# A change to a kernel

A Trainium2 kernel in raw Bass. Each change is traced through the code before it is run; then its result is given, and at the end why.

## The inputs

From the reference program:

~~~python
kernel_name = 'mk_rec_standalone_d1_rec_r8_f9ca40'
~~~

The reference program's inputs, by name, type and shape:

~~~text
r_user_idx: int32 [512]
r_context_idx: int32 [512, 3]
L0_rec_edge_index: int32 [2, 200000]
L0_rec_user_emb: float32 [12500, 32]
L0_rec_service_emb: float32 [6250, 32]
L0_rec_W1: float32 [32, 32]
L0_rec_b1: float32 [32]
L0_rec_W2: float32 [32, 32]
L0_rec_b2: float32 [32]
L0_rec_fc_W: float32 [128, 6250]
L0_rec_fc_b: float32 [6250]
~~~

## The kernel

This version passes the check below. Parts that the changes do not touch are left out, as marked.

~~~python
import concourse.bass as bass
from concourse import mybir
from contextlib import ExitStack
F32 = mybir.dt.float32
F16 = mybir.dt.float16
BF16 = mybir.dt.bfloat16
FP8 = mybir.dt.float8e4
I32 = mybir.dt.int32
I16 = mybir.dt.int16
U8 = mybir.dt.uint8
U16 = mybir.dt.uint16
U32 = mybir.dt.uint32
# ... lines 13 to 15 left out
P = 128
D = 32
D3 = 3 * D
N = 6250
NH = -(-N // P)
# ... lines 21 to 23 left out
E = 200000
EC = E // P
ET = E - EC * P
USED = EC + 1
JH = -(-USED // P)
T = JH * P
BATCH = 512
BB = BATCH // P
CTX = 3
USERS = 12500
BANK = 512
PLO = 7
LEVELS = 16
SUBC = 1 << (LEVELS - PLO)
# ... lines 38 to 43 stand in the diff
MULT = 4
LOW, HIGH, HW = 64, 100, 25
ROWS = 128
BCOL = 130
NBATCH = USED // BCOL
BUFS = 3
BMAX = USED - (NBATCH - 1) * BCOL
UNITS = 8
WORDS = HW
GC = 4
SIZES = [1, 2, 2] + [GC] * 11
NG = len(SIZES)
# ... lines 56 to 65 left out
ONE_BITS = 0x3F800000
# ... lines 67 to 72 left out
GT = -(-USED // U) * U
TURNS_G = GT // U
def float_of_bits(bits):
    import numpy as np
    return float(np.array([bits], np.int32).view(np.float32)[0])
def sort_plan():
    plan, domain = [], "T"
    for level in range(1, LEVELS + 1):
        for bit in range(level - 1, -1, -1):
            d = "T" if bit < PLO else "J"
            if d != domain:
                plan.append(("turn", level, domain))
                domain = d
            plan.append(("stage", level, bit, bit == level - 1 and level > 1, d))
    return plan
def batch_cols(n):
    return n * BCOL, (n + 1) * BCOL if n < NBATCH - 1 else USED
# ... lines 90 to 100 left out
def scale_of(g):
    return 2.0 ** (86 - (first_chunk(g) >> 23 - K_DCH))
# ... lines 103 to 116 left out
def gcn_kernel(nc, user_idx, context_idx, edge_index, user_emb, service_emb,
# ... lines 118 to 121 left out
    ordered = nc.dram_tensor("ordered_keys", (T * P, 1), F32).ap()
    flag_table = nc.dram_tensor("flag_table", (P, 3), F32).ap()
    PLAN = sort_plan()
    CHUNKS = [(c, min(BANK, T - c)) for c in range(0, T, BANK)]
    NQ = len(CHUNKS)
    NCH = [(c, min(BANK, N - c)) for c in range(0, N, BANK)]
    ZC = [(c, min(16, NH - c)) for c in range(0, NH, 16)]
    ctx = ExitStack()
    with ctx:
        def sem(name):
            return ctx.enter_context(nc.semaphore(name))
# ... lines 133 to 146 left out
        chan_i = sb("chan_i", [P, PLO], I32)
        bit_i = sb("bit_i", [P, PLO], I32)
        guard_i = sb("guard_i", [P, 1], I32)
        unit_key = sb("unit_key", [P, NH], F32)
        sign = sb("sign", [P, PLO], F32)
        half2 = sb("half2", [P, 2], F32)
        base2 = sb("base2", [P, NQ2], F32)
        dch_i = sb("dch_i", [P, NH], I32)
        row_i = sb("row_i", [P, 1], I32)
        low_key = sb("low_key", [P, NH], F32)
        step_i = sb("step_i", [P, NH], I32)
        wide_i = sb("wide_i", [P, NH], I32)
# ... lines 159 to 161 left out
        zero_row = sb("zero_row", [1, BANK], BF16)
# ... lines 163 to 170 left out
        sums_s = sb("sums_s", [P, NS * ROWS], F32)
        flag_row = sums_s[0:1, 0:3 * P]
        column_diff = sb("column_diff", [ROWS, NS, HIGH - 2], F32)
# ... lines 174 to 177 left out
        window = sb("window", [P, NQ2, NH], I32)
        flags = sb("flags", [P, 3], F32)
        bad = sb("bad", [1, 1], I32)
# ... lines 181 to 184 left out
        uidx = sb("uidx", [P, BB], I32)
        cidx = sb("cidx", [P, BB, CTX], I32)
        idx_f = sb("idx_f", [P, BB * (CTX + 1)], F32)
        neg_f = sb("neg_f", [P, BB * (CTX + 1)], F32)
        ucl = sb("ucl", [P, BB], I32)
        ccl = sb("ccl", [P, BB * CTX], I32)
        feat = sb("feat", [P, BB, P], F32)
        ARENA = 181888
        arena = sb("arena", [P, ARENA], U8)
        def at(offset, size, dt):
            return arena[:, offset:offset + size].bitcast(dt)
        ADJ0 = 2 * OH_HALF
        adj_at = [ADJ0 + k * SLOT_BYTES for k in range(SLOTS)] + [0, SLOT_BYTES]
        adj8 = [at(o, SLOT_BYTES, FP8).rearrange("p (m c two) -> p m c two", c=P, two=2) for o in adj_at]
        adj16 = [at(o, SLOT_BYTES, U16) for o in adj_at[:SLOTS]]
        src32 = [at(h * OH_HALF, OH_SIDE, I32) for h in range(2)]
        src8 = [at(h * OH_HALF, OH_SIDE, FP8).rearrange("p (n c) -> p n c", c=P) for h in range(2)]
        dst32 = [at(h * OH_HALF + OH_SIDE, OH_SIDE, I32).rearrange("p (k i n) -> p i k n", k=4, i=8) for h in range(2)]
# ... lines 203 to 211 left out
        code = at(o, NT * 4, I32)
        o += NT * 4
        mid_i, top_i, one_i, place_i, mid_d, top_d = (at(o + k * NT * 4, NT * 4, I32) for k in range(6))
# ... lines 215 to 225 left out
        X0_AT = ARENA - NH * D * 4
        X0 = at(X0_AT, NH * D * 4, F32).rearrange("p (h f) -> p h f", f=D)
        assert PARTS0 + 2 * PART_B <= X0_AT
        TB = T * 4
        SAME0 = adj_at[2]
        same = at(SAME0, JH * (P - MULT) * 4, F32).rearrange("p (j t) -> p j t", t=P - MULT)
        follow = at(SAME0 + TB, JH * MULT * 4, F32).rearrange("p (j k) -> p j k", k=MULT)
        same2 = at(SAME0 + TB + JH * MULT * 4, JH * MULT * 4, F32).rearrange("p (j k) -> p j k", k=MULT)
        KEYS0 = -(-(SAME0 + TB + 2 * JH * MULT * 4) // 64) * 64
        keys = [at(KEYS0 + k * TB, TB, F32) for k in range(2)]
        FREE = KEYS0 + 2 * TB
        assert FREE <= SAME0 + SLOT_BYTES
        bit4 = at(0, 4 * TB, U32).rearrange("p (k n) -> p k n", k=4)
        o = 4 * TB
        HIGH4_B = 4 * USED * 2
        high4 = at(o, HIGH4_B, BF16).rearrange("p (j n) -> p j n", j=4)
# ... lines 242 to 258 stand in the diff
        def wide3(k):
            return wide(k).rearrange("p (h f) -> p h f", f=D)
        g_lo, g_hi, g_src = wide(0), wide(1), wide(2).bitcast(I32)
        g_int = [wide(k).bitcast(I32) for k in (3, 4)]
        g_hi_wide, g_x, g_y = wide3(5), wide3(6), wide3(7)
        g_spread = [wide3(8), wide3(9)]
        o = 10 * GT * 4
        g_oh = [at(o + k * P * 4, P * 4, F32) for k in range(2)]
        o += 2 * P * 4
        g_rows = [at(o + k * D * 4, D * 4, F32) for k in range(U)]
        o += U * D * 4
        g_stage = at(o, U * 4, I32)
        o += U * 4
        g_zero = arena[0:1, o:o + BANK * 4].bitcast(F32)
        E0 = ADJ0 + SLOTS * SLOT_BYTES
        OUT_W = [2 * BANK] * 5 + [N - 10 * BANK]
        OUT_AT = [sum(OUT_W[:k]) for k in range(len(OUT_W))]
        RES_B = max(OUT_W) * 4
        res = at(E0, 4 * RES_B, F32).rearrange("p (k n) -> p k n", k=4)
        featT = at(E0 + 4 * RES_B, BATCH * 4, F32)
        xt = at(E0 + 4 * RES_B + BATCH * 4, 4 * GC * D * 4, F32).rearrange("p (k h f) -> p k h f", k=4, f=D)
        pp = [ctx.enter_context(nc.psum_tensor(f"pp{k}", [P, 2 * BANK], F32)) for k in range(3)]
        psY = ctx.enter_context(nc.psum_tensor("psY", [P, BANK], F32))
        psX = ctx.enter_context(nc.psum_tensor("psX", [P, BANK], F32))
        ps = [pp[k // 2][:, k % 2 * BANK:(k % 2 + 1) * BANK] for k in range(4)]
# ... lines 284 to 289 stand in the diff
        counted, sums_set, glue_in, glue_out, root_in, root_out, dis_ready, windows = map(sem, ("counted", "sums_set", "glue_in", "glue_out", "root_in", "root_out", "dis_ready", "windows"))
        rest_ready, part_out, clamped, users_in = map(sem, ("rest_ready", "part_out", "clamped", "users_in"))
        ordered_out, follow_in, flags_set, flags_sum, bad_set = map(sem, ("ordered_out", "follow_in", "flags_set", "flags_sum", "bad_set"))
        gat = [sem(f"gat{k}") for k in range(RING)]
        low_set = sem("low_set")
        clipped, masked, picked, fields, made1, hot_ready = map(sem, ("clipped", "masked", "picked", "fields", "made1", "hot_ready"))
        filled, evicted, y_done, y_set, x_set, x_turned, x_copied, z_done, x_done = map(sem, ("filled", "evicted", "y_done", "y_set", "x_set", "x_turned", "x_copied", "z_done", "x_done"))
        blocks_zero, octal_set, w1_turned, w1_copied, w1_done, w1_set = map(sem, ("blocks_zero", "octal_set", "w1_turned", "w1_copied", "w1_done", "w1_set"))
        spilled = [sem(f"spilled{k}") for k in range(SLOTS)]
        loaded = [sem(f"loaded{k}") for k in range(5)]
        y2_done, y2_read, table_ready = map(sem, ("y2_done", "y2_read", "table_ready"))
        table_out = [sem(f"table_out{k}") for k in range(4)]
        rows_in = [sem(f"rows_in{b}") for b in range(BB)]
        feat_T, feat_copied, fc_mm, fc_read = map(sem, ("feat_T", "feat_copied", "fc_mm", "fc_read"))
        stored = [sem(f"stored{k}") for k in range(4)]
        g_edges, g_set, g_parted, g_x_ready, g_table, g_staged, g_stage_free = map(sem, ("g_edges", "g_set", "g_parted", "g_x_ready", "g_table", "g_staged", "g_stage_free"))
        g_slot_free, g_spread_ready, g_mm, g_summed, g_x_set, g_turned, g_added, g_turn, g_wide = map(sem, ("g_slot_free", "g_spread_ready", "g_mm", "g_summed", "g_x_set", "g_turned", "g_added", "g_turn", "g_wide"))
        g_copied, g_z, g_chain = map(sem, ("g_copied", "g_z", "g_chain"))
        g_rows_in = [sem(f"g_rows_in{k}") for k in range(U)]
        def walk(on_stage, on_turn):
            stages = turns = 0
            for n, step in enumerate(PLAN):
                if step[0] == "stage":
                    on_stage(step, n % 2, stages, turns)
                    stages += 1
                else:
                    on_turn(step, n % 2, stages, turns)
                    turns += 1
            return stages, turns
        skip = lambda *a: None
        STAGES, TURNS = walk(skip, skip)
        sorted_rows = keys[len(PLAN) % 2]
# ... lines 322 to 327 stand in the diff
            end = TURN_STAGES[HIST_END] + turn_weight * HIST_END
            return min(total, -(-total * (stages + turn_weight * turns) // end))
        def units_by(stages, turns):
            return share_of(NBATCH * UNITS, 3, stages, turns)
        def words_by(stages, turns):
            return share_of(NBATCH * WORDS, 2, stages, turns)
        AHEAD = 7
        tiles_by = []
        for k in range(DONE_TURN + 1):
            early = TURN_STAGES[k] - AHEAD
            n = sum(t <= early for t in TURN_STAGES[:k])
            ready = min(units_by(early, n) // UNITS, words_by(early, max(n - 1, 0)) // WORDS)
            fit = tiles_by[-1] + 15 * (TURN_STAGES[k] - TURN_STAGES[k - 1]) + 20 if k else 14 * AHEAD
            tiles_by.append(min(fit, batch_cols(ready - 1)[1] if ready else 0))
        assert tiles_by[-1] == USED
        for k in range(DONE_TURN + 1):
            n = max(-(-units_by(TURN_STAGES[k], k + 1) // UNITS), -(-words_by(TURN_STAGES[k], k) // WORDS)) - 1
            assert n < BUFS or tiles_by[k] >= batch_cols(n - BUFS)[1], (k, n)
# ... lines 346 to 348 left out
        KEPT = [g % SLOTS for g in ORDER[:SLOTS]] + [3, 4]
        place2 = [KEPT[i % 5] for i in range(NG)]
        NSPILL = NG - 3
        def adj_tile(slot, n):
            return adj8[slot][:, n // 2, :, n % 2]
        def write_out(eng, mine):
            out_v = out.rearrange("(p b) n -> p b n", b=BB)
            for n in range(mine, BB * len(OUT_W), 2):
                b, j = divmod(n, len(OUT_W))
                eng.wait_ge(fc_read, b * len(NCH) + sum(1 for c, w in NCH if c < OUT_AT[j] + OUT_W[j]))
                eng.dma_start(out_v[:, b, OUT_AT[j]:OUT_AT[j] + OUT_W[j]], res[:, n % 4, 0:OUT_W[j]]).then_inc(stored[n % 4], 16)
# ... lines 360 to 369 stand in the diff
            for k in range(GC):
                sp.dma_start(W1b[k * D:(k + 1) * D, k * D:(k + 1) * D], W1).then_inc(weights_in, 16)
                sp.dma_start(W2b[k * D:(k + 1) * D, k * D:(k + 1) * D], W2).then_inc(weights_in, 16)
            sp.dma_start(bias[:, 0, :], b1[None, :].to_broadcast((P, D))).then_inc(weights_in, 16)
            sp.dma_start(bias[:, 1, :], b2[None, :].to_broadcast((P, D))).then_inc(weights_in, 16)
            sp.dma_start(uidx[:], user_idx.rearrange("(p b) -> p b", p=P)).then_inc(heads_in, 16)
            sp.dma_start(cidx[:], context_idx.rearrange("(p b) c -> p b c", p=P)).then_inc(heads_in, 16)
            sp.wait_ge(sorted_to, STAGES + 1)
            for a, b in ((0, 7), (7, JH)):
                sp.dma_start(ordered[a * P * P:b * P * P, :].rearrange("(j q t) o -> q j (t o)", q=P, t=P), rows[:, a:b, :]).then_inc(ordered_out, 16)
            sp.wait_ge(ordered_out, 32)
# ... lines 381 to 407 left out
            with sp.Else():
                sp.wait_ge(g_set, 1)
                for row, tile in ((1, g_int[0]), (0, g_src)):
                    sp.dma_start(tile[:, 0:EC], edge_index[row, 0:EC * P].rearrange("(p t) -> p t", p=P)).then_inc(g_edges, 16)
                    sp.dma_start(tile[0:ET, EC:EC + 1], edge_index[row, EC * P:E].rearrange("(p t) -> p t", t=1)).then_inc(g_edges, 16)
# ... lines 413 to 423 left out
        def _(pool):
# ... lines 425 to 428 left out
            iota(chan_i[:], [[0, PLO]], 0, 1)
# ... lines 430 to 433 left out
            pool.wait_ge(sorted_to, 2)
            for pad in cols_pad:
                ins = nc.gpsimd.memset(pad, 0)
# ... lines 437 to 463 left out
                        pool.wait_ge(g_staged, i + (1 + layer * TURNS_G))
                        for j in range(U):
                            pool.wait_ge(g_slot_free, i * U + (j + 1 + layer * GT))
                            pool.sem_inc(g_turn, 1)
                            nc.gpsimd.indirect_dma_start(g_rows[j], None, messages,
                                bass.IndirectOffsetOnAxis(ap=g_stage[:, j:j + 1], axis=0)).then_inc(g_rows_in[j], 16)
            for k in range(4):
                pool.wait_ge(table_out[k], 16 * len(range(k, NG, 4)))
            for b in range(BB):
                for c in range(CTX):
                    nc.gpsimd.indirect_dma_start(feat[:, b, D * (c + 1):D * (c + 2)], None, table,
# ... lines 475 to 481 stand in the diff
                act.wait_ge(w1_turned, r + 1)
                nc.scalar.copy(X_T[:, 0:w * P], pp[2][:, 0:w * P]).then_inc(w1_copied, 1)
                act.wait_ge(w1_done, r + 1)
                nc.scalar.copy(X0[:, 4 * GC * r:4 * GC * r + c // D, :].rearrange("p h f -> p (h f)"), pp[2][:, BANK:BANK + c]).then_inc(w1_set, 1)
            act.wait_ge(codes_set, 1)
            for j in range(4):
                ins = nc.scalar.activation(high4[:, j, :], high_i[:, 0:USED], ACT.Identity, bias=neg_place[:, j:j + 1])
            ins.then_inc(places_set, 1)
            act.wait_ge(places_set, 1)
            issued = [0]
            def steps(upto):
                while issued[0] < upto:
                    n, u = divmod(issued[0], WORDS)
                    c0, c1 = batch_cols(n)
                    if u == 0 and n >= BUFS:
                        act.wait_ge(batch_used, n - BUFS + 1)
                    ins = nc.scalar.activation(cols8[n % BUFS][:, 4 * u:4 * u + 4, 0:c1 - c0], high4[:, :, c0:c1], ACT.Sign,
                                               bias=neg_word[:, u:u + 1], saturate=False)
                    if u == WORDS - 1:
                        ins.then_inc(steps_ready, 1)
                    issued[0] += 1
            def on_turn(step, cur, stages, turns):
                steps(words_by(stages, turns))
# ... lines 505 to 513 stand in the diff
                                                   scale=sign[:, level - PLO:level - PLO + 1])
                    else:
                        for b in range(w // P):
                            s = -1.0 if ((c // P + b) // (half // P)) % 2 else 1.0
                            ins = nc.scalar.mul(dst[:, c + b * P:c + (b + 1) * P], ps[q][:, b * P:(b + 1) * P], s)
                    ins.then_inc(moved, 1)
                if turns == DONE_TURN:
                    act.wait_ge(counted, 1)
                    nc.scalar.copy(sums_s[:], psY[:, 0:NS * ROWS]).then_inc(sums_set, 1)
                    act.wait_ge(root_in, 1)
                    nc.scalar.activation(dis[:], tmp49[:], ACT.Sqrt).then_inc(root_out, 1)
            walk(skip, on_turn)
# ... lines 526 to 582 left out
            with act.If(is_bad == 0):
                for i, g in enumerate(ORDER):
# ... lines 585 to 587 left out
                    act.wait_ge(g_table, 16 * (layer + 1))
                    with act.Fori(0, TURNS_G) as i:
                        act.wait_ge(g_stage_free, i + (1 + layer * TURNS_G))
                        nc.scalar.copy(g_stage, g_src[:, bass.ds(i * U, U)]).then_inc(g_staged, 1)
                for g in range(NG):
                    write_table(g, g)
            write_out(act, 1)
        @block.vector
        def _(dve):
            n_chain = [0]
            def link(ins):
                n_chain[0] += 1
# ... lines 600 to 608 stand in the diff
                V.tensor_scalar(bit_i[:, q:q + 1], chan_i[:, q:q + 1], q, 1, ALU.arith_shift_right, ALU.bitwise_and)
            V.tensor_scalar(neg_word[:], iota_lo[:, 0:HW], -4.0, 0.5, ALU.mult, ALU.add)
            V.tensor_scalar(neg_place[:], iota_lo[:, 0:4], -1.0, None, ALU.mult)
            link(V.tensor_scalar(diff[:], iota_lo[:], chan[:], None, ALU.subtract))
            V.tensor_scalar(ident[:], diff[:], 0.0, None, ALU.is_equal)
            V.tensor_scalar(guard_i[:], bit_i[:, 0:1], 31, GUARD, ALU.logical_shift_left, ALU.bitwise_or)
            link(V.tensor_scalar(sign[:], bit_i[:], -2.0, 1.0, ALU.mult, ALU.add))
            def late_constants():
                V.tensor_scalar(identb[:], diff[:], 0.0, UNIT, ALU.is_equal, ALU.mult)
                dve.wait_ge(weights_in, 16 * (2 * GC + 2))
                V.tensor_scalar(W2b[:], W2b[:], 1 / UNIT, None, ALU.mult)
                V.tensor_scalar(above[:], diff[:], 0.0, None, ALU.is_gt)
# ... lines 621 to 623 left out
                V.tensor_scalar(row_i[:, 0:1], chan_i[:, 0:1], 63, K_BLK, ALU.bitwise_and, ALU.logical_shift_left)
                V.tensor_scalar(step_i[:], dch_i[:], 23 - K_DCH, None, ALU.arith_shift_right)
                link(V.tensor_scalar(dch_i[:], dch_i[:], K_DCH, None, ALU.logical_shift_left))
                V.tensor_scalar(dch_i[:], dch_i[:], GUARD, None, ALU.bitwise_or)
                V.tensor_scalar(wide_i[:], step_i[:], 1.0, 54.0, ALU.mult, ALU.add)
                V.tensor_copy(prefix[:, 0:64], above[:, 0:64])
                V.tensor_scalar(prefix[:, 64:P], above[:, 64:P], half2[:, 1:2], None, ALU.mult)
                for q in range(NQ2):
                    V.tensor_scalar(base2[:, q:q + 1], half2[:, 1:2], float(SUBC * P), float(q * 2 * SUBC * P), ALU.mult, ALU.add)
                link(V.memset(flags[:], 0.0))
                V.tensor_scalar(unit_key[:].bitcast(I32), wide_i[:], 23, None, ALU.logical_shift_left)
                V.tensor_tensor(low_key[:].bitcast(I32), dch_i[:], row_i[:, 0:1].to_broadcast((P, NH)), ALU.bitwise_or)
                V.tensor_tensor(prefix[:], prefix[:], same_block[:], ALU.subtract)
# ... lines 637 to 662 stand in the diff
            def histogram(upto):
                while issued[0] < upto:
                    n, u = divmod(issued[0], UNITS)
                    c0, c1 = batch_cols(n)
                    if u == 0 and n >= BUFS:
                        dve.wait_ge(batch_used, n - BUFS + 1)
                    if u == 0 and n == BUFS - 1:
                        dve.wait_ge(w1_set, 4)
                    ins = V.tensor_scalar(rows32[n % BUFS][:, u, :, 0:c1 - c0], bit4[:, :, c0:c1].bitcast(I32), abs(6 - u), TWOS,
                                          ALU.logical_shift_left if u <= 6 else ALU.arith_shift_right, ALU.bitwise_and)
                    if u == UNITS - 1:
                        ins.then_inc(words_ready, 1)
                    issued[0] += 1
            def exchange(o_low, o_high, low, high, turned_sign):
                if turned_sign:
                    V.scalar_tensor_tensor(out=o_low, in0=high, scalar=-1.0, in1=low, op0=ALU.mult, op1=ALU.min)
                    return V.scalar_tensor_tensor(out=o_high, in0=high, scalar=-1.0, in1=low, op0=ALU.mult, op1=ALU.max)
                V.tensor_tensor(o_low, low, high, ALU.min)
                return V.tensor_tensor(o_high, low, high, ALU.max)
            def clamp_indices():
                dve.wait_ge(heads_in, 32)
                for lo, cnt, src, dst, size in ((0, BB, uidx[:], ucl[:], USERS), (BB, BB * CTX, cidx[:].rearrange("p b c -> p (b c)"), ccl[:], N)):
                    f, g = idx_f[:, lo:lo + cnt], neg_f[:, lo:lo + cnt]
                    link(V.tensor_copy(f, src))
                    link(V.tensor_scalar(g, f, 0.0, float(size), ALU.is_lt, ALU.mult))
                    link(V.tensor_tensor(f, f, g, ALU.add))
                    link(V.tensor_scalar(f, f, 0.0, float(size - 1), ALU.max, ALU.min))
                    link(V.tensor_copy(dst, f))
                dve.sem_inc(clamped, 1)
            def glue_matrices():
# ... lines 693 to 696 left out
                link(V.tensor_scalar(to_block[:, 1, :], ident[:], half2[:, 1:2], 0.25, ALU.mult, ALU.mult))
                link(V.tensor_tensor(next_less[:], ident[:, 0:HIGH - 2], next_less[:], ALU.subtract))
            def glue(part):
                if part == 0:
                    dve.wait_ge(glue_out, 1)
                    V.tensor_copy(column_diff[:].rearrange("p s b -> p (s b)"), psX[0:ROWS, 0:NS * (HIGH - 2)]).then_inc(glue_in, 1)
                elif part == 1:
                    dve.wait_ge(glue_out, 2)
                    link(V.tensor_scalar(deg[:], psX[:, 0:NH], 1.0, None, ALU.add))
# ... lines 706 to 708 left out
                elif part == 2:
                    dve.wait_ge(glue_out, 3)
                    link(V.tensor_scalar(once[:], psX[:, 192:192 + NH], float(P), None, ALU.is_gt))
                    V.tensor_reduce(flags[:, 0:1], once[:], axis=AX.X, op=ALU.max)
                    V.tensor_copy(row_sum[:], psX[0:NH, 50:50 + 2 * NQ2].rearrange("p (s o) -> p s o", o=1).to_broadcast((NH, 2 * NQ2, 64))).then_inc(glue_in, 1)
                elif part == 3:
                    dve.wait_ge(glue_out, 4)
                    V.tensor_tensor(window[:], psX[:, 64:64 + 64 * NQ2].rearrange("p (q c) -> p q c", c=64)[:, :, 0:NH],
                                    base2[:].rearrange("p (q o) -> p q o", o=1).to_broadcast((P, NQ2, NH)), ALU.add).then_inc(windows, 1)
                    dve.wait_ge(root_out, 1)
                    link(V.tensor_tensor(step49[:], dis[:], dis[:], ALU.mult))
                    link(V.tensor_tensor(step49[:], step49[:], deg[:], ALU.mult))
                    link(V.tensor_scalar(step49[:], step49[:], -0.5, 1.5, ALU.mult, ALU.add))
                    V.tensor_tensor(dis[:], dis[:], step49[:], ALU.mult).then_inc(dis_ready, 1)
            GLUE_AT = {TURN_STAGES[DONE_TURN] + d: part for part, d in enumerate((2, 4, 6, 8))}
            def on_stage(step, cur, stages, turns):
                histogram(units_by(stages, turns))
                if stages in GLUE_AT:
                    glue(GLUE_AT[stages])
                _, level, bit, mirror, domain = step
                s, t = keys[cur], keys[1 - cur]
                dve.wait_ge(sorted_to, stages + 1)
                h = 1 << (bit if domain == "T" else bit - PLO)
# ... lines 732 to 766 stand in the diff
                if turns == HIST_END:
                    late_constants()
                if turns == HIST_END + 1:
                    glue_matrices()
                    clamp_indices()
                if turns == LAST_TURN:
                    V.tensor_copy(same_bf[:], same_block[:, 0:NH])
                    dve.wait_ge(batch_used, NBATCH)
                    V.memset(follow, 0.0)
                    dve.wait_ge(w1_set, 4)
                    dve.wait_ge(dis_ready, 1)
                    V.scalar_tensor_tensor(out=X0, in0=X0, scalar=1 / UNIT, in1=dis_w(0, NH), op0=ALU.mult, op1=ALU.mult).then_inc(rest_ready, 1)
            walk(on_stage, on_turn)
# ... lines 780 to 782 left out
            def flag_rows():
                link(V.tensor_tensor(same, rows[:, :, MULT:P], rows[:, :, 0:P - MULT], ALU.is_equal))
                V.scalar_tensor_tensor(out=same, in0=rows[:, :, MULT:P], scalar=pad, in1=same, op0=ALU.is_lt, op1=ALU.mult,
                                       accum_out=flags[:, 1:2]).then_inc(flags_set, 1)
            def flag_ends():
                dve.wait_ge(follow_in, 16 * JH)
                link(V.tensor_tensor(same2, rows[:, :, P - MULT:P], follow, ALU.is_equal))
                V.scalar_tensor_tensor(out=same2, in0=follow, scalar=pad, in1=same2, op0=ALU.is_lt, op1=ALU.mult,
                                       accum_out=flags[:, 2:3]).then_inc(flags_set, 1)
            less_part(1)
            dve.wait_ge(sorted_to, STAGES + 1)
            flag_rows()
            less_part(2)
            def group_masks(g):
                w = chunks_of(g)
                k0, _ = ring_at(g, 0)
# ... lines 799 to 801 left out
                V.tensor_scalar(mk16[:, k0:k0 + w, :, :].rearrange("p k q t -> p (k q t)"), gath[:, k0:k0 + w, :, :].rearrange("p k q t -> p (k q t)"),
                                0.0, 32768.0, ALU.max, ALU.min).then_inc(masked, 1)
            def group_fields(g):
# ... lines 805 to 811 left out
                mid, top, one, place, mid2, top2 = (t[:, 0:nt] for t in (mid_i, top_i, one_i, place_i, mid_d, top_d))
                V.tensor_scalar(mid, m, 18, 7, ALU.arith_shift_right, ALU.bitwise_and)
                V.tensor_scalar(one, m, 10, 3 << 26, ALU.logical_shift_left, ALU.bitwise_and)
                V.tensor_scalar(top, m, 21, 3, ALU.arith_shift_right, ALU.bitwise_and)
                V.tensor_scalar(place, m, 3, 3 << 26, ALU.logical_shift_left, ALU.bitwise_and)
                link(V.tensor_scalar(mid2, m, 2, 7 << 23, ALU.arith_shift_right, ALU.bitwise_and))
                V.tensor_scalar(top2, m, 28, 7, ALU.arith_shift_right, ALU.bitwise_and)
                V.scalar_tensor_tensor(out=place, in0=place, scalar=float(ONE_BITS), in1=mid2, op0=ALU.add, op1=ALU.add)
                V.tensor_copy(mid_16[:, 0:nt, :], mid.rearrange("p (n o) -> p n o", o=1).to_broadcast((P, nt, 2)))
                for k in range(2):
                    ins = V.tensor_scalar(one[:, k::2], one[:, k::2], ONE8[k], None, ALU.bitwise_or)
                link(ins)
                V.tensor_tensor(octets[:, 0:nt, :].rearrange("p n (w k) -> p n w k", k=2), octal[:, 0:nt, :].rearrange("p n (w k) -> p n w k", k=2),
                                mid_16[:, 0:nt, :].rearrange("p n (o k) -> p n o k", o=1).to_broadcast((P, nt, 4, 2)), ALU.is_equal)
                for v in range(4):
                    V.scalar_tensor_tensor(out=quads[:, v, 0:nt], in0=top, scalar=float(v), in1=one.bitcast(F32), op0=ALU.is_equal, op1=ALU.mult)
                for v in range(4):
                    ins = V.scalar_tensor_tensor(out=bit32[:, v, 0:nt], in0=top2, scalar=float(v + 2), in1=place.bitcast(F32), op0=ALU.is_equal, op1=ALU.mult)
                ins.then_inc(made1, 1)
            def one_hots(g, h):
# ... lines 832 to 841 left out
                for i in range(8):
                    ins = V.tensor_scalar(dst32[h][:, i, :, 0:n], bit32[:, :, a:b].bitcast(I32), abs(6 - i), TWOS,
                                          ALU.logical_shift_left if i <= 6 else ALU.arith_shift_right, ALU.bitwise_and)
# ... lines 845 to 847 left out
            def nodes_one(x, g, joined):
                c, w = first_chunk(g), chunks_of(g)
                joined(V.tensor_tensor(x, x, dis_w(c, w), ALU.mult))
                joined(V.tensor_tensor(x, x, bias[:, 0:1, :].to_broadcast((P, w, D)), ALU.add))
                return V.scalar_tensor_tensor(out=x, in0=x, scalar=0.0, in1=dis_w(c, w), op0=ALU.max, op1=ALU.mult)
            def post_sum(g):
# ... lines 854 to 856 left out
                link(V.tensor_reduce(x, thirds_of(y_s[:, g % 2, :], w), axis=AX.X, op=ALU.add))
                nodes_one(x, g, link).then_inc(x_set, 1)
# ... lines 859 to 865 left out
            def post_split(g):
                dve.wait_ge(z_done, g + 1)
                split_z(g, link, xs[:, g % 2, 0:chunks_of(g), :]).then_inc(x_done, 1)
            def set_bad():
                dve.wait_ge(flags_sum, 32)
                link(V.tensor_reduce(worst[:], flag_row, axis=AX.X, op=ALU.max))
# ... lines 872 to 899 left out
            def to_table(i, g, x, joined):
                w = chunks_of(g)
                joined(V.tensor_tensor(x, x, dis_w(first_chunk(g), w), ALU.mult))
                V.tensor_tensor(x, x, bias[:, 1:2, :].to_broadcast((P, w, D)), ALU.add).then_inc(table_ready, 1)
            with dve.If(is_bad == 0):
                for i, g in enumerate(ORDER):
# ... lines 906 to 909 left out
                    V.tensor_reduce(x, thirds_of(pp[i % 3], chunks_of(g)), axis=AX.X, op=ALU.add).then_inc(y2_read, 1)
                    dve.wait_ge(y2_read, i + 1)
                    to_table(i, g, x, link)
            with dve.Else():
                V.memset(g_zero, 0.0)
                V.memset(g_src[:, EC:GT], 0)
                V.memset(g_int[0][:, EC:GT], -P).then_inc(g_set, 1)
                dve.wait_ge(g_edges, 64)
                dve.wait_ge(g_set, 1)
                for k, (shift, mask, o) in enumerate(((0, P - 1, g_lo), (PLO, -1, g_hi))):
                    if k:
                        dve.wait_ge(g_parted, 2 * k)
                    V.tensor_scalar(g_int[1], g_int[0], shift, mask, ALU.arith_shift_right, ALU.bitwise_and).then_inc(g_parted, 1)
# ... lines 923 to 931 left out
                for layer in range(2):
                    p = parts[layer]
                    V.tensor_tensor(g_x, p[:, :, 1, :], p[:, :, 2, :], ALU.add).then_inc(g_added, 1)
                    dve.wait_ge(g_added, layer + 1)
                    joined(V.tensor_tensor(g_x, g_x, p[:, :, 0, :], ALU.add))
# ... lines 937 to 949 left out
                    for k, (c, w) in enumerate(ZC):
                        ins = V.tensor_tensor(g_y[:, c:c + w, :], ps[k][:, 0:w * D].rearrange("p (h f) -> p h f", f=D), g_x[:, c:c + w, :], ALU.add)
# ... lines 952 to 975 left out
            for b in range(BB):
                for c, w in NCH:
# ... lines 978 to 984 left out
                    V.tensor_tensor(res[:, u % 4, c - OUT_AT[j]:c - OUT_AT[j] + w], bank(n)[:, 0:w], fcb[:, c:c + w], ALU.add).then_inc(fc_read, 1)
                    n += 1
        @block.tensor
        def _(pe):
            MM = nc.tensor.matmul
            pe.wait_ge(sorted_to, 1)
# ... lines 991 to 993 left out
            for r in range(4):
# ... lines 995 to 1005 left out
                for j in mine:
                    w = min(GC, NH - j * GC) * D
                    ins = MM(pp[2][:, BANK + (j - 4 * r) * P:BANK + (j - 4 * r) * P + w], X_T[0:w, (j - 4 * r) * P:(j - 4 * r + 1) * P],
# ... lines 1009 to 1011 left out
            def count_tiles(upto):
                for t in range(counted_to[0], upto):
                    n = min(t // BCOL, NBATCH - 1)
                    c0, c1 = batch_cols(n)
                    i = t - c0
                    if i == 0:
                        if n == 0:
                            pe.wait_ge(pads_zero, 1)
                        pe.wait_ge(words_ready, n + 1)
                        pe.wait_ge(steps_ready, n + 1)
                    s = t // SUBC
                    ins = MM(psY[:, ROWS * s:ROWS * (s + 1)], cols8[n % BUFS][:, :, i], rows8[n % BUFS][:, :, i, :], start=False, stop=False)
                    if t == c1 - 1:
                        ins.then_inc(batch_used, 1)
                counted_to[0] = max(counted_to[0], upto)
            def on_turn(step, cur, stages, turns):
                src = keys[cur]
                if turns <= DONE_TURN:
# ... lines 1030 to 1042 stand in the diff
                if turns == DONE_TURN:
                    pe.wait_ge(sums_set, 1)
                    for s in range(NS):
                        ins = MM(psX[0:ROWS, (HIGH - 2) * s:(HIGH - 2) * (s + 1)], sums_s[:, ROWS * s:ROWS * (s + 1)], next_less[:], start=True, stop=True)
                    ins.then_inc(glue_out, 1)
                    pe.wait_ge(glue_in, 1)
                    halves = column_diff[:].rearrange("p s (c k) -> p s k c", k=2)
                    for s in range(NS):
                        for k in range(2):
                            MM(psX[:, 0:NH], to_low[0:ROWS, k, :], halves[:, s, k, :], start=(s == 0 and k == 0), stop=(s == NS - 1 and k == 1))
                    for q in range(NQ2):
                        for h in range(2):
# ... lines 1055 to 1072 left out
            walk(skip, on_turn)
# ... lines 1074 to 1156 left out
            with pe.If(is_bad == 0):
                for i, g in enumerate(ORDER):
# ... lines 1159 to 1173 left out
            with pe.Else():
# ... lines 1175 to 1177 left out
                for layer in range(2):
# ... lines 1179 to 1183 left out
                    for k, (c, w) in enumerate(ZC):
                        MM(ps[k][:, 0:w * D], g_zero[:, 0:P], g_zero[:, 0:w * D], start=True, stop=False)
                    with pe.Fori(0, TURNS_G) as i:
                        for j in range(U):
                            pe.wait_ge(g_spread_ready, i * U + (j + 1 + layer * GT))
                            for k, (c, w) in enumerate(ZC):
                                ins = MM(ps[k][:, 0:w * D], g_oh[j % 2], g_spread[j % 2][:, c:c + w, :].rearrange("p h f -> p (h f)"), start=False, stop=False)
                            ins.then_inc(g_mm, 1)
                    for k, (c, w) in enumerate(ZC):
# ... lines 1193 to 1220 left out
def kernel(**inputs):
# ... lines 1222 to 1227 left out
    for name in _INS:
        a = _np.ascontiguousarray(inputs[name])
        arrays[f"in_{name}_dram"] = a
        args.append(nc.dram_tensor(f"in_{name}_dram", a.shape, _mybir.dt.from_np(a.dtype), kind="ExternalInput").ap())
    args.append(nc.dram_tensor("out_dram", (BATCH, N), _mybir.dt.float32, kind="ExternalOutput").ap())
# ... lines 1233 to 1235 left out
~~~

## The check

Each version is built for the chip and then run in the instruction-level simulator with its race detector on. The run must end, and the outputs must be finite and agree with the reference within bounds. A version can fail by a data race, a semaphore race, a deadlock, NaN or inf, wrong values, a read of memory that it has not written, or a refusal by the build. The simulator fills memory that was never written with NaN and refuses most reads of bytes that still belong to an earlier tile. The race detector takes semaphore waits and drains, with what follows from them, as order. Queue order serves between TensorE's matmuls and transposes, except in the row-tile case below; on another engine it does not order a compute instruction's write after an earlier compute instruction's read, whatever the distance. It also counts as data races, when nothing orders them, two engines on one PSUM bank and 32-partition quadrant, reads included; two matmuls from different row tiles of one tiling mode into one bank and quadrant; and two Pool instructions in which different Q7 cores both read or both write the same 16 partitions, the cores being counted from each operand's start partition. A wait on an engine's compute instruction covers its earlier compute instructions. Most reads of SBUF or PSUM bytes last written under another tensor's name are refused, padding included.

## Change 1, to the kernel above

~~~diff
--- before.py
+++ after.py
@@ -38,6 +38,11 @@
 NS = -(-T // SUBC)
 NQ2 = NS // 2
 FRONT = 2 * SUBC
+MAIN = USED // P * P
+SIDE = EC - MAIN
+WIDE = USED + P
+SHORT = 12
+assert NS == 4 and T - MAIN == P and USED - MAIN <= 1 << SHORT - PLO
 GUARD = 1 << 29
 K_DCH, K_BLK, K_DST = 21, 15, 7
 PAD_KEY = GUARD | 63 << K_DCH | 63 << K_BLK
@@ -242,17 +247,18 @@
         o += HIGH4_B
         ROWS_B, COLS_B = ROWS * BMAX, P * BMAX
         rows_at, cols_at = [o, FREE, FREE + ROWS_B + COLS_B], [o + ROWS_B, FREE + ROWS_B, o + ROWS_B + COLS_B]
-        assert o + ROWS_B + 2 * COLS_B + 2 * TB <= KEYS0 and FREE + 2 * ROWS_B + COLS_B <= X0_AT
+        assert o + ROWS_B + 2 * COLS_B + 2 * WIDE * 4 <= KEYS0 and FREE + 2 * ROWS_B + COLS_B <= X0_AT
         X_T = at(rows_at[BUFS - 1], BANK * 4, F32)
         rows32 = [at(k, ROWS_B, I32).rearrange("p (k i n) -> p i k n", k=4, n=BMAX) for k in rows_at]
         rows8 = [at(k, ROWS_B, FP8).rearrange("p (w n j) -> p w n j", n=BMAX, j=4) for k in rows_at]
         cols8 = [at(k, COLS_B, FP8).rearrange("p (c n) -> p c n", n=BMAX) for k in cols_at]
         cols_pad = [at(k + HIGH * BMAX, (P - HIGH) * BMAX, I32) for k in cols_at]
         high_i = at(cols_at[2], TB, I32)
-        dst_i, src_i = (at(rows_at[0] + k * TB, TB, I32) for k in range(2))
-        place_c, half_c = (at(cols_at[2] + COLS_B + k * TB, TB, I32) for k in range(2))
-        mid_c, one_s = (at(rows_at[1] + k * TB, TB, I32) for k in range(2))
-        assert 2 * TB <= ROWS_B
+        WB = WIDE * 4
+        dst_i, src_i = (at(rows_at[0] + k * WB, WB, I32) for k in range(2))
+        place_c, half_c = (at(cols_at[2] + COLS_B + k * WB, WB, I32) for k in range(2))
+        mid_c, one_s = (at(rows_at[1] + k * WB, WB, I32) for k in range(2))
+        assert 2 * WB <= ROWS_B
         assert TB <= HIGH * BMAX
         def wide(k):
             return at(k * GT * 4, GT * 4, F32)
@@ -284,6 +290,7 @@
         bank = lambda n: pp[n % BANKS // 2][:, n % 2 * BANK:(n % 2 + 1) * BANK]
         psT = psX[:, 200:200 + P]
         psZ = psX[:, 336:336 + P]
+        side_in = sem("side_in")
         edges_in, nodes_in, weights_in, heads_in, fc_in = map(sem, ("edges_in", "nodes_in", "weights_in", "heads_in", "fc_in"))
         edges_set, consts, chain, sorted_to, front_sorted, turned, moved = map(sem, ("edges_set", "consts", "chain", "sorted_to", "front_sorted", "turned", "moved"))
         codes_set, places_set, pads_zero, words_ready, steps_ready, batch_used = map(sem, ("codes_set", "places_set", "pads_zero", "words_ready", "steps_ready", "batch_used"))
@@ -322,6 +329,11 @@
         rows = sorted_rows.rearrange("p (j t) -> p j t", t=P)
         TURN_STAGES = []
         walk(skip, lambda step, cur, stages, turns: TURN_STAGES.append(stages))
+        cols_of = lambda level: T if level <= SHORT else MAIN
+        pieces_of = lambda level: [(q, c, w) for q, (c, w) in enumerate(CHUNKS) if c < cols_of(level)]
+        PIECES = [0]
+        walk(skip, lambda step, cur, stages, turns: PIECES.append(PIECES[-1] + len(pieces_of(step[1]))))
+        SHORT_DONE = SHORT * (SHORT + 1) // 2
         LAST_TURN, DONE_TURN = TURNS - 1, TURNS - 2
         HIST_END = DONE_TURN - 2
         def share_of(total, turn_weight, stages, turns):
@@ -360,10 +372,14 @@
         block = ctx.enter_context(nc.Block())
         @block.sync
         def _(sp):
-            sp.dma_start(dst_i[:, 0:EC], edge_index[1, 0:EC * P].rearrange("(p t) -> p t", p=P)).then_inc(edges_in, 16)
+            sp.dma_start(dst_i[:, 0:MAIN], edge_index[1, 0:MAIN * P].rearrange("(p t) -> p t", p=P)).then_inc(edges_in, 16)
             sp.wait_ge(edges_set, 1)
             for row, tile in ((1, dst_i), (0, src_i)):
-                sp.dma_start(tile[0:ET, EC:EC + 1], edge_index[row, EC * P:E].rearrange("(p t) -> p t", t=1)).then_inc(edges_in, 16)
+                sp.dma_start(tile[0:SIDE, USED:WIDE], edge_index[row, MAIN * P:EC * P].rearrange("(p t) -> p t", t=P)).then_inc(edges_in, 16)
+                sp.dma_start(tile[SIDE:SIDE + 1, USED:USED + ET], edge_index[row, EC * P:E].rearrange("(p t) -> p t", p=1)).then_inc(edges_in, 16)
+            for row, tile in ((1, dst_i), (0, src_i)):
+                sp.dma_start(tile[:, MAIN:EC], edge_index[row, MAIN * P:EC * P].rearrange("(p t) -> p t", p=P)).then_inc(side_in, 16)
+                sp.dma_start(tile[0:ET, EC:EC + 1], edge_index[row, EC * P:E].rearrange("(p t) -> p t", t=1)).then_inc(side_in, 16)
             sp.dma_start(X0[:, 0:FULL, :], service_emb[0:FULL * P, :].rearrange("(h l) f -> l h f", l=P)).then_inc(nodes_in, 16)
             sp.dma_start(X0[0:TAIL, FULL, :], service_emb[FULL * P:N, :]).then_inc(nodes_in, 16)
             sp.wait_ge(blocks_zero, 1)
@@ -475,7 +491,7 @@
                         bass.IndirectOffsetOnAxis(ap=ccl[:, b * CTX + c:b * CTX + c + 1], axis=0)).then_inc(rows_in[b], 16)
         @block.scalar
         def _(act):
-            act.dma_start(src_i[:, 0:EC], edge_index[0, 0:EC * P].rearrange("(p t) -> p t", p=P)).then_inc(edges_in, 16)
+            act.dma_start(src_i[:, 0:MAIN], edge_index[0, 0:MAIN * P].rearrange("(p t) -> p t", p=P)).then_inc(edges_in, 16)
             for r in range(4):
                 w = min(4, NW - 4 * r)
                 c = min(4 * GC, NH - 4 * GC * r) * D
@@ -505,9 +521,9 @@
                 dst = keys[1 - cur]
                 _, level, left = step
                 half = 1 << max(level + 1 - PLO - 1, 0)
-                for q, (c, w) in enumerate(CHUNKS):
-                    act.wait_ge(turned, NQ * turns + q + 1)
-                    if left == "T" or level == LEVELS:
+                for q, c, w in pieces_of(level):
+                    act.wait_ge(turned, PIECES[turns] + q + 1)
+                    if left == "T" or level == LEVELS or level == SHORT and c == MAIN:
                         ins = nc.scalar.copy(dst[:, c:c + w], ps[q][:, 0:w])
                     elif half < P:
                         ins = nc.scalar.activation(dst[:, c:c + w], ps[q][:, 0:w], ACT.Copy,
@@ -600,9 +616,9 @@
                 ins.then_inc(chain, 1)
                 dve.wait_ge(chain, n_chain[0])
             V = nc.vector
-            V.memset(src_i[:, EC:T], 0)
+            V.memset(src_i[:, EC:WIDE], -P)
             V.memset(X0[:, FULL, :], 0.0)
-            V.memset(dst_i[:, EC:T], -P).then_inc(edges_set, 1)
+            V.memset(dst_i[:, EC:WIDE], -P).then_inc(edges_set, 1)
             V.memset(zero_row[:], 0.0)
             dve.wait_ge(consts, 1)
             for q in range(PLO):
@@ -637,26 +653,29 @@
                 link(V.tensor_tensor(same_block[:], same_block[:], ident[:], ALU.add))
                 V.scalar_tensor_tensor(out=same_block[:], in0=diff[:], scalar=-64.0, in1=same_block[:], op0=ALU.is_equal, op1=ALU.add)
                 V.tensor_tensor(low_key[:], low_key[:], unit_key[:], ALU.subtract).then_inc(low_set, 1)
-            dve.wait_ge(edges_in, 64)
-            k0, k1 = keys[0].bitcast(I32), keys[1].bitcast(I32)
-            V.tensor_scalar(k1, dst_i, P - 1, K_DST, ALU.bitwise_and, ALU.logical_shift_left)
-            V.tensor_scalar(k0, dst_i, K_DCH - 7, 63 << K_DCH, ALU.logical_shift_left, ALU.bitwise_and)
+            dve.wait_ge(edges_in, 96)
+            k0 = keys[0].bitcast(I32)
+            pad = float_of_bits(PAD_KEY)
+            V.tensor_scalar(mid_c, dst_i, P - 1, K_DST, ALU.bitwise_and, ALU.logical_shift_left)
+            V.tensor_scalar(place_c, dst_i, K_DCH - 7, 63 << K_DCH, ALU.logical_shift_left, ALU.bitwise_and)
             link(V.tensor_scalar(one_s, src_i, K_BLK - 7, 63 << K_BLK, ALU.logical_shift_left, ALU.bitwise_and))
-            V.scalar_tensor_tensor(out=k1, in0=src_i, scalar=P - 1, in1=k1, op0=ALU.bitwise_and, op1=ALU.bitwise_or)
-            link(V.tensor_tensor(k0, k0, one_s, ALU.bitwise_or))
-            pad = float_of_bits(PAD_KEY)
-            V.memset(k0[ET:P, EC:EC + 1].bitcast(F32), pad)
-            link(V.memset(k0[:, EC + 1:T].bitcast(F32), pad))
-            V.scalar_tensor_tensor(out=k0, in0=k1, scalar=guard_i[:, 0:1], in1=k0, op0=ALU.bitwise_xor, op1=ALU.bitwise_or).then_inc(sorted_to, 1)
+            V.scalar_tensor_tensor(out=mid_c, in0=src_i, scalar=P - 1, in1=mid_c, op0=ALU.bitwise_and, op1=ALU.bitwise_or)
+            link(V.tensor_tensor(place_c, place_c, one_s, ALU.bitwise_or))
+            for to, a, b in ((0, 0, MAIN), (MAIN, USED, WIDE)):
+                ins = V.scalar_tensor_tensor(out=k0[:, to:to + b - a], in0=mid_c[:, a:b], scalar=guard_i[:, 0:1], in1=place_c[:, a:b],
+                                             op0=ALU.bitwise_xor, op1=ALU.bitwise_or)
+            ins.then_inc(sorted_to, 1)
             dve.wait_ge(sorted_to, 1)
-            V.tensor_scalar(high_i, dst_i, 6, None, ALU.arith_shift_right).then_inc(codes_set, 1)
-            for side, (node, at_bit) in enumerate(((dst_i, 0), (src_i, PLO))):
-                V.tensor_scalar(place_c, node, 26 - at_bit, 3 << 26, ALU.logical_shift_left, ALU.bitwise_and)
-                V.tensor_scalar(mid_c, node, 21 - at_bit, 7 << 23, ALU.logical_shift_left, ALU.bitwise_and)
-                link(V.tensor_scalar(half_c, node, 5 + at_bit, 1, ALU.arith_shift_right, ALU.bitwise_and))
-                link(V.scalar_tensor_tensor(out=place_c, in0=place_c, scalar=float(ONE_BITS), in1=mid_c, op0=ALU.add, op1=ALU.add))
+            dve.wait_ge(side_in, 64)
+            V.tensor_scalar(high_i[:, 0:USED], dst_i[:, 0:USED], 6, None, ALU.arith_shift_right).then_inc(codes_set, 1)
+            place, mid, in_half = place_c[:, 0:USED], mid_c[:, 0:USED], half_c[:, 0:USED]
+            for side, (node, at_bit) in enumerate(((dst_i[:, 0:USED], 0), (src_i[:, 0:USED], PLO))):
+                V.tensor_scalar(place, node, 26 - at_bit, 3 << 26, ALU.logical_shift_left, ALU.bitwise_and)
+                V.tensor_scalar(mid, node, 21 - at_bit, 7 << 23, ALU.logical_shift_left, ALU.bitwise_and)
+                link(V.tensor_scalar(in_half, node, 5 + at_bit, 1, ALU.arith_shift_right, ALU.bitwise_and))
+                link(V.scalar_tensor_tensor(out=place, in0=place, scalar=float(ONE_BITS), in1=mid, op0=ALU.add, op1=ALU.add))
                 for half in range(2):
-                    ins = V.scalar_tensor_tensor(out=bit4[:, 2 * side + half, :], in0=half_c, scalar=float(half), in1=place_c.bitcast(F32),
+                    ins = V.scalar_tensor_tensor(out=bit4[:, 2 * side + half, 0:USED], in0=in_half, scalar=float(half), in1=place.bitcast(F32),
                                                  op0=ALU.is_equal, op1=ALU.mult)
                 link(ins)
             issued = [0]
@@ -732,35 +751,25 @@
                 neg = mirror and domain == "J"
                 way = slice(None, None, -1) if mirror else slice(None)
                 def columns(c0, c1):
-                    whole = (c1 - c0) // (2 * h)
-                    o = c0 + whole * 2 * h
-                    rest = c1 - o
-                    if whole:
-                        sv = s[:, c0:o].rearrange("p (q two h) -> p q two h", two=2, h=h)
-                        tv = t[:, c0:o].rearrange("p (q two h) -> p q two h", two=2, h=h)
-                        ins = exchange(tv[:, :, 0, :], tv[:, :, 1, way], sv[:, :, 0, :], sv[:, :, 1, way], neg)
-                    if rest:
-                        w = max(rest - h, 0)
-                        a = o + (h - w if mirror else 0)
-                        if w:
-                            ins = exchange(t[:, a:a + w], t[:, o + h:c1][:, way], s[:, a:a + w], s[:, o + h:c1][:, way], neg)
-                        a, b = (o, o + min(rest, h) - w) if mirror or not w else (o + w, o + h)
-                        if b > a:
-                            ins = V.tensor_copy(t[:, a:b], s[:, a:b])
-                    return ins
+                    sv = s[:, c0:c1].rearrange("p (q two h) -> p q two h", two=2, h=h)
+                    tv = t[:, c0:c1].rearrange("p (q two h) -> p q two h", two=2, h=h)
+                    return exchange(tv[:, :, 0, :], tv[:, :, 1, way], sv[:, :, 0, :], sv[:, :, 1, way], neg)
+                if stages == SHORT_DONE and s is not sorted_rows:
+                    V.tensor_copy(sorted_rows[:, MAIN:T], s[:, MAIN:T])
+                end = cols_of(level)
                 to_turn = turns < TURNS and stages + 1 == TURN_STAGES[turns]
                 from_turn = turns and stages == TURN_STAGES[turns - 1]
                 if to_turn or from_turn:
                     if from_turn:
-                        dve.wait_ge(moved, NQ * (turns - 1) + FRONT // BANK)
+                        dve.wait_ge(moved, PIECES[turns - 1] + FRONT // BANK)
                     ins = columns(0, FRONT)
                     if to_turn:
                         ins.then_inc(front_sorted, 1)
                     if from_turn:
-                        dve.wait_ge(moved, NQ * turns)
-                    ins = columns(FRONT, T)
+                        dve.wait_ge(moved, PIECES[turns])
+                    ins = columns(FRONT, end)
                 else:
-                    ins = columns(0, T)
+                    ins = columns(0, end)
                 ins.then_inc(sorted_to, 1)
             def on_turn(step, cur, stages, turns):
                 histogram(units_by(stages, turns + 1))
@@ -1030,13 +1039,13 @@
                     count_tiles(tiles_by[turns])
                 if turns == DONE_TURN:
                     MM(psY[:, :], zero_row[0:1, 0:P], zero_row[0:1, :], start=False, stop=True).then_inc(counted, 1)
-                for q, (c, w) in enumerate(CHUNKS):
+                for q, c, w in pieces_of(step[1]):
                     if c == 0:
                         pe.wait_ge(front_sorted, turns + 1)
                     elif c == FRONT:
                         pe.wait_ge(sorted_to, stages + 1)
                     if turns:
-                        pe.wait_ge(moved, NQ * (turns - 1) + q + 1)
+                        pe.wait_ge(moved, PIECES[turns - 1] + q + 1)
                     for b in range(w // P):
                         ins = nc.tensor.transpose(ps[q][:, b * P:(b + 1) * P], src[:, c + b * P:c + (b + 1) * P], ident[:])
                     ins.then_inc(turned, 1)
~~~

### Trace

1. Hunks in order.
- Constants: MAIN = 1563 // 128 * 128 = 1536, SIDE = 1562 - 1536 = 26, WIDE = 1691, SHORT = 12. Also T = 1664, EC = 1562, ET = 64, NS = 4.
- Arena: `dst_i, src_i, place_c, half_c, mid_c, one_s` widen from T to WIDE columns; one assert changes.
- New semaphore `side_in`.
- `cols_of`, `pieces_of`, `PIECES`, `SHORT_DONE` = 78.
- SP: edge loads split over `edges_in` and `side_in`.
- ACT: shorter `src_i` load; turn copies over `pieces_of`.
- DVE: memsets to WIDE; key building through `mid_c` and `place_c`; histogram codes limited to USED columns.
- DVE stages: `columns` simplified, one `tensor_copy` of the last block, waits from PIECES.
- PE: transposes over `pieces_of`.

2. Asserts and space. T - MAIN = 128 and USED - MAIN = 27 <= 32, so the first assert holds. BMAX = 1563 - 11 * 130 = 133 and ROWS_B = 17024, while 2 * WB = 2 * 6764 = 13528, so that assert holds. The arena assert grows by 216 bytes; SLOT_BYTES is in left-out lines, so its total cannot be formed.

3. `edges_in`. Increments: SP's MAIN load 16, two SIDE loads and two ET loads 64, ACT's load 16, in total 96. `dve.wait_ge(edges_in, 96)` therefore needs all six. `side_in` gets four DMAs, 64, and `dve.wait_ge(side_in, 64)` needs all of those. Neither count is short, and neither threshold can be met by a subset.

4. Do the memsets collide with the loads? They cover columns 1562 to 1690. The MAIN loads touch 0 to 1535, disjoint. SP's other edge loads follow `sp.wait_ge(edges_set, 1)`, whose increment sits on the `dst_i` memset and covers the `src_i` memset before it on DVE. The side loads into `USED:WIDE` and into column EC are ordered after the memsets. Closed.

5. Which columns does each load define? The `edges_in` set defines 0:1536 and, on partitions 0 to 26 only, columns in 1563:1691, where the memsets define the rest. The `side_in` set writes `tile[:, MAIN:EC]`, columns 1536 to 1561, and `tile[0:ET, EC:EC + 1]`, column 1562 on partitions 0 to 63, in both `dst_i` and `src_i`.

6. What do the first key instructions read? After `dve.wait_ge(edges_in, 96)` comes `V.tensor_scalar(mid_c, dst_i, P - 1, K_DST, ...)`. No slice is taken: the operand is all 1691 columns, including 1536 to 1562. The same holds for `place_c` from `dst_i`, `one_s` from `src_i`, and the `scalar_tensor_tensor` reading `src_i`.
- The side DMAs are issued by SP after its `edges_in` DMAs, with no wait on DVE's reads.
- `dve.wait_ge(side_in, 64)` stands only after the key build and after `dve.wait_ge(sorted_to, 1)`.
So can the `side_in` writes overlap these reads? Does `edges_in` reaching 96 imply that they landed? No: they carry another semaphore and are issued later. Are they held back until the reads finish? No: SP's only wait before them is `edges_set`. The Trainium skill's DMA page says completion is not FIFO per issuing engine and that the ordering an author has is the completion semaphore. The DVE read of columns 1536 to 1562 and the DMA write of the same bytes are unordered. This is a data race, although the results in those columns are discarded.

7. Are they discarded? The key output loop uses `(0, 0, MAIN)` and `(MAIN, USED, WIDE)`, taking columns 0:1536 and 1563:1691. The middle columns never enter `k0`; the histogram later recomputes from loaded data. So the values survive, but the access does not stop being a conflict. Depending on timing, the columns 1536 to 1561 may also be unwritten when read, since no memset covers them in the printed lines. The race does not depend on that timing.

8. Pads. For dst = -128: -128 << 14 masked by 63 << 21 gives 63 << 21; for src, -128 << 8 masked gives 63 << 15; both low parts are 0. XOR with `guard_i` gives PAD_KEY with the partition's sign, the value that the removed memsets with the same XOR gave. Closed by the loop writing `k0`.

9. Column EC's pad src changes from 0 to -128 in the histogram. Its `place` becomes 0x4F000000, finite, the same as a real block 31 gives. The pad's dst gives high = -2. With `neg_word` starting at 0.5 and falling, and `neg_place` at or below 0, the sign inputs are at most -1.5 for word 0 and lower afterwards, so every step is -1 and differences between neighbours cancel. No fault here.

10. Stage shapes. For levels up to 12, h <= 64 in T and <= 16 in J, and `columns(1024, 1664)` spans 640 columns, a multiple of 128. From level 13 the end is 1536, and h up to 256 divides the 512-column span. The removed rest handling is not needed. PIECES adds 4 per turn to level 12 and 3 afterwards; PE, ACT and DVE use the same table. The DVE wait `PIECES[turns - 1] + FRONT // BANK` asks for two pieces, both present. Closed.

11. Where is the finished last block? Levels 1 to 12 hold 78 stages and 10 turns. Stage 77 is plan step 87: it reads keys[1] and writes keys[0]. Level 13 begins with bit 12, domain J, so step 88 is a turn into keys[1], limited by `pieces_of(13)` to 0:1536. Stage 78 is step 89, so s = keys[1] and t = keys[0]. PLAN has 136 + 18 = 154 steps, so `sorted_rows` is keys[0].

12. The guard `s is not sorted_rows` is true at stage 78. `V.tensor_copy(sorted_rows[:, MAIN:T], s[:, MAIN:T])` then copies keys[1]'s block into keys[0]. keys[1] holds stage 76's output, before the bit 0 exchange, since the turn skipped it. The sorted block in keys[0] is overwritten by one whose neighbouring pairs are not yet ordered. Order is fine: stage 78's `dve.wait_ge(sorted_to, stages + 1)` = 79 covers both producers if that wait precedes the copy, which the left-out-free part of `on_stage` shows. This is a second fault, of values. How many edges are missed depends on the gather masks in left-out lines, so whether the bounds are exceeded is not settled.

13. SHORT turn out of J at level 12: `level == SHORT and c == MAIN` uses a plain copy, right for a block with no level 13. No fault.

14. Ranking. Step 6 is met first, before sorting starts, and on every schedule: DVE reads whole `dst_i` and `src_i` while the `side_in` DMAs to columns 1536 to 1562 are ordered by nothing until the later wait. Step 12 comes later and would give wrong sorted rows. An unwritten read at step 6 is possible but timing-dependent. The forecast is a data race on `dst_i`/`src_i` in SBUF.

Verdict before the run: it fails with a data race (chance of passing: 3 in 100).

### Result

The version failed with a data race.

~~~text
RaceCondition: Single-core race (core 0)
READ(arena) without proper synchronization with prior op WRITE(arena) that updates side_in to 16, but this READ only waited on side_in >= 0. The prior op is SDMA packets on HWDGE queue of SP (qSPDynamicHW) engines 0,1,2,3,4,5,6,7,8,9,10,11,12,13,14,15 (#5 on engine 0).
Prior Instruction I-58 :  SP DMACopy out=[dt.int32@arena_set+11318:[[45472, 128], [1, 26]]] in=[dt.int32@in_L0_rec_edge_index_dram_set+396608:[[26, 128], [1, 26]]] queue=qSPDynamicHW mode=Copy oob_is_err=True cce_op=AluOpType.bypass single_packet=False ant_dge_precooked=True  update:S[side_in]+=16
Current Instruction I-2257 : DVE TensorScalarPtr wait:S[edges_in]>=96 out=[dt.int32@arena_set+30448:[[45472, 128], [1, 1691]]] in=[dt.int32@arena_set+9782:[[45472, 128], [1, 1691]], 127, 7] op0=AluOpType.bitwise_and reverse0=False op1=AluOpType.logical_shift_left reverse1=False apply_transpose=False is_tensor_scalar_addr=False is_scalar_tensor_tensor=False is_tensor_tensor_scan=False negate_second_output=False 
~~~

## Trying a fix

Step 6 found it: I-58 is SP's `side_in` load of `dst_i` columns 1536 to 1561 (11318 - 9782 = 1536); I-2257 reads all 1691 after `edges_in` 96. Slicing the key build closes it and keeps the late side wait. Step 12's stale copy is mended too.

~~~diff
--- before.py
+++ after.py
@@ -657,10 +657,10 @@
             k0 = keys[0].bitcast(I32)
             pad = float_of_bits(PAD_KEY)
-            V.tensor_scalar(mid_c, dst_i, P - 1, K_DST, ALU.bitwise_and, ALU.logical_shift_left)
-            V.tensor_scalar(place_c, dst_i, K_DCH - 7, 63 << K_DCH, ALU.logical_shift_left, ALU.bitwise_and)
-            link(V.tensor_scalar(one_s, src_i, K_BLK - 7, 63 << K_BLK, ALU.logical_shift_left, ALU.bitwise_and))
-            V.scalar_tensor_tensor(out=mid_c, in0=src_i, scalar=P - 1, in1=mid_c, op0=ALU.bitwise_and, op1=ALU.bitwise_or)
-            link(V.tensor_tensor(place_c, place_c, one_s, ALU.bitwise_or))
             for to, a, b in ((0, 0, MAIN), (MAIN, USED, WIDE)):
+                V.tensor_scalar(mid_c[:, a:b], dst_i[:, a:b], P - 1, K_DST, ALU.bitwise_and, ALU.logical_shift_left)
+                V.tensor_scalar(place_c[:, a:b], dst_i[:, a:b], K_DCH - 7, 63 << K_DCH, ALU.logical_shift_left, ALU.bitwise_and)
+                link(V.tensor_scalar(one_s[:, a:b], src_i[:, a:b], K_BLK - 7, 63 << K_BLK, ALU.logical_shift_left, ALU.bitwise_and))
+                V.scalar_tensor_tensor(out=mid_c[:, a:b], in0=src_i[:, a:b], scalar=P - 1, in1=mid_c[:, a:b], op0=ALU.bitwise_and, op1=ALU.bitwise_or)
+                link(V.tensor_tensor(place_c[:, a:b], place_c[:, a:b], one_s[:, a:b], ALU.bitwise_or))
                 ins = V.scalar_tensor_tensor(out=k0[:, to:to + b - a], in0=mid_c[:, a:b], scalar=guard_i[:, 0:1], in1=place_c[:, a:b],
                                              op0=ALU.bitwise_xor, op1=ALU.bitwise_or)
@@ -755,6 +755,6 @@
                     tv = t[:, c0:c1].rearrange("p (q two h) -> p q two h", two=2, h=h)
                     return exchange(tv[:, :, 0, :], tv[:, :, 1, way], sv[:, :, 0, :], sv[:, :, 1, way], neg)
-                if stages == SHORT_DONE and s is not sorted_rows:
-                    V.tensor_copy(sorted_rows[:, MAIN:T], s[:, MAIN:T])
+                if stages == SHORT_DONE and t is not sorted_rows:
+                    V.tensor_copy(sorted_rows[:, MAIN:T], t[:, MAIN:T])
                 end = cols_of(level)
                 to_turn = turns < TURNS and stages + 1 == TURN_STAGES[turns]
~~~

Both key passes now touch only columns that `edges_in` 96 or the memsets define, and the `side_in` loads write columns 1536 to 1562, so the accesses are disjoint. The extra `link` calls raise `chain` and its waits together. At stage 78 `t` is `keys[0]`, which is `sorted_rows`, so the finished block stays. The main risk is a further fault in lines left out, such as a reader that rests on the old edge layout. Chance of passing: 82 in 100.

The patched version passed the check.

The run confirms that slicing the key build ends the reported race; the patched version was not run on a chip. The patch cures the fault for the check and gives up neither the separate `side_in` wait nor its overlap with the key build; it costs two more `link` waits. The stage 78 hunk was not tested alone: it rests on the recounted parity, by which its guard is false and the copy is never issued.

## Why change 1 failed

The deciding rule is in the Trainium skill's DMA page: the ordering an author has is the completion semaphore, and a wait on `edges_in` says nothing about later DMAs that raise `side_in`. Before the change, one wait for 64 covered all four edge loads.

By the code a chip's output would not suffer from this race (not run): the writes of `k0` take only columns 0:1536 and 1563:1691, and the middle columns of `mid_c` and `place_c` are rewritten for the histogram after the `side_in` wait.

On a chip. Only the checker objects to this; by the code and the pages no harm to the result on a chip follows (not run).

The trace in hindsight. Step 6 decided it, and step 7 rightly found the racing columns discarded. Step 1 miscounts one thing: two arena asserts change, not one, as step 2 itself treats them; nothing rests on it.

The recount of steps 11 and 12 holds: 78 stages, 10 turns and level 13's first turn put stage 78 at plan step 89, which reads `keys[1]`; the plan's 154 steps make `sorted_rows` `keys[0]`, so the copy in the failing version brings back the block from before the last bit 0 exchange. Since both hunks went into one run, its pass does not show whether the check would have caught the stale block. The pass also supports steps 9 and 10 within the simulator. The arena sum in step 2 was left open because `SLOT_BYTES` is not printed; the build accepted it.

To carry over. When a load is split so that some columns signal another semaphore, check every reader that still takes the whole tile. Even if it later discards those columns, it must be ordered after their load too, as by the wait for them, or take a slice that leaves them out, or, where they already hold written bytes, the load must be ordered after the reader, as by a wait that holds it back until the reader is done.
